# A change to a kernel

A Trainium2 kernel in raw Bass. Each change is traced through the code before it is run; then its result is given, and at the end why.

## The inputs

From the reference program:

~~~python
kernel_name = 'mk_xattn_ffn_d4_seqx_r8_213d5e'
~~~

The reference program's inputs, by name, type and shape:

~~~text
x: float32 [32, 64, 128]
ctx_1024: float32 [32, 64, 128]
mask_SxS2_ff0: float32 [64, 64]
L0_xattn_Lx: float32 [16, 128, 64]
L0_xattn_Ly: float32 [16, 128, 64]
L0_xattn_Lo: float32 [1, 16, 1, 64]
L0_xattn_Tx: float32 [16, 128, 64]
L0_xattn_Ty: float32 [16, 128, 64]
L0_xattn_To0: float32 [1, 16, 1, 64]
L0_xattn_To1: float32 [1, 1, 128]
L0_ffn_Wqkv: float32 [6, 128, 3072]
L0_ffn_q_scale: float32 [6, 64]
L0_ffn_k_scale: float32 [6, 64]
L0_ffn_Wo: float32 [6, 1024, 128]
L0_ffn_ln_g: float32 [6, 128]
L0_ffn_ln_b: float32 [6, 128]
L0_ffn_W1: float32 [6, 128, 682]
L0_ffn_b1: float32 [6, 682]
L0_ffn_W2: float32 [6, 341, 128]
L0_ffn_b2: float32 [6, 128]
L1_xattn_w_q: float32 [128, 128]
L1_xattn_b_q: float32 [128]
L1_xattn_w_k: float32 [128, 128]
L1_xattn_b_k: float32 [128]
L1_xattn_w_v: float32 [128, 128]
L1_xattn_b_v: float32 [128]
L1_xattn_w_out: float32 [128, 128]
L1_xattn_b_out: float32 [128]
L1_ffn_weight: float8_e4m3fn [128, 128]
L1_ffn_weight_scale: float32 []
L1_ffn_bias: float32 [128]
L2_xattn_Wq: float32 [128, 128]
L2_xattn_Wk: float32 [128, 128]
L2_xattn_Wv: float32 [128, 128]
L2_xattn_Wo: float32 [128, 128]
L2_xattn_bo: float32 [128]
L2_ffn_Wfc_s: float32 [128, 512]
L2_ffn_bfc_s: float32 [512]
L2_ffn_Wproj_s: float32 [512, 128]
L2_ffn_bproj_s: float32 [128]
L2_ffn_Wr: float32 [128, 8]
L2_ffn_Wfc: float32 [8, 128, 512]
L2_ffn_bfc: float32 [8, 512]
L2_ffn_Wproj: float32 [8, 512, 128]
L2_ffn_bproj: float32 [8, 128]
L3_xattn_Wq: float32 [128, 128]
L3_xattn_bq: float32 [128]
L3_xattn_Wk: float32 [128, 128]
L3_xattn_bk: float32 [128]
L3_xattn_Wv: float32 [128, 128]
L3_xattn_bv: float32 [128]
L3_xattn_Wo: float32 [128, 128]
L3_xattn_bo: float32 [128]
L3_ffn_Wp: float32 [128, 128]
L3_ffn_sim_matrix: float32 [8, 128]
L3_ffn_temperature: float32 []
L3_ffn_W1: float32 [8, 128, 512]
L3_ffn_b1: float32 [8, 512]
L3_ffn_W2: float32 [8, 512, 128]
L3_ffn_b2: float32 [8, 128]
~~~

## The kernel

This version passes the check below. Parts that the changes do not touch are left out, as marked.

~~~python
from contextlib import ExitStack
import numpy as np
import concourse.bass as bass
from concourse import mybir
F32 = mybir.dt.float32
BF16 = mybir.dt.bfloat16
I32 = mybir.dt.int32
ALU = mybir.AluOpType
ACT = mybir.ActivationFunctionType
AX = mybir.AxisListType
P = 128
SEQ = 64
TILES = 16
HEADS, HD = 16, 64
PAIRS = HEADS // 2
# ... lines 16 to 23 left out
def build(nc, a, out):
    ctx = ExitStack()
    with ctx:
# ... lines 27 to 54 left out
        k.qT = sb("qT", [P, 2, PAIRS, P])
        k.kT = sb("kT", [P, 2, PAIRS, P])
# ... lines 57 to 59 left out
        k.probT = sb("probT", [P, PAIRS, P])
        k.oT = sb("oT", [P, PAIRS, 2, P])
# ... lines 62 to 68 left out
        k.py = pb("py", [P, 512])
# ... lines 70 to 73 left out
        k.a_ty = k.a_ty.rearrange("p (h n) -> p h n", h=PAIRS)
        k.a_lo = sb("a_lo", [P, PAIRS])
        k.a_to0 = sb("a_to0", [P, PAIRS])
# ... lines 77 to 79 left out
        k.b_wo = sb("b_wo", [P, PAIRS, P])
# ... lines 81 to 109 left out
        k.s_v = sb("s_v", [P, 2, 2, PAIRS, 2, 9])
# ... lines 111 to 199 left out
        k.pT_psum = sem("pT_psum", PHANTOM)
# ... lines 201 to 274 left out
        k.d.exp = sem("small_exp", PHANTOM)
        k.d.biased = sem("small_biased")
        k.d.rden = sem("small_rden", PHANTOM)
        k.d.pT_psum = sem("small_pT_psum", PHANTOM)
# ... lines 279 to 346 left out
def scores_tensor(pe, k, s):
    for h in range(PAIRS):
# ... lines 349 to 370 left out
def softmax_shift_vector(dve, k, T, s, logits):
    dve.tensor_reduce(by_pair(k.top[:, s, :]), logits, AX.X, ALU.max).then_inc(k.top_ready, 1)
    dve.wait_ge(k.top_ready, T + 1)
    for i, (heads, shifted) in enumerate(zip(HALVES, (k.low_shifted, k.shifted))):
        dve.tensor_tensor(by_pair(k.logit[:, s, heads, :]), logits[:, 4 * i:4 * i + 4, :, :],
                          by_pair(k.top[:, s, heads])[:, :, :, None].broadcast_to([P, PAIRS // 2, 2, SEQ]),
# ... lines 377 to 442 left out
def layers_tensor(pe, k):
# ... lines 444 to 454 left out
    def cross_queries(g):
# ... lines 456 to 460 left out
        for h in range(PAIRS):
# ... lines 462 to 464 left out
    def cross_keys(g):
# ... lines 466 to 471 left out
        for h in range(PAIRS):
# ... lines 473 to 495 left out
    def cross_rows(g):
# ... lines 497 to 501 left out
        for h in range(PAIRS):
            mm = pe.matmul(k.py[:, 0:P], k.oT[:, h, g % 2, :], k.a_ty[:, h, :], start=(h == 0), stop=(h == PAIRS - 1))
# ... lines 504 to 512 left out
    def queries(g):
        T, d = FIRST + g, g // TILES
        if g < TILES:
            pe.wait_ge(k.z_ready, g // 4 + 1)
        else:
            pe.wait_ge(k.z_fed, (g - TILES) // 4 + 1)
        pe.wait_ge(k.bq_loaded, 32 * (d + 1))
        if g > 1:
            pe.wait_ge(k.qT_ready, T - 1)
        elif g:
            pe.wait_ge(k.q_turned, T)
        else:
            pe.wait_ge(k.qT_ready, T)
        for c in range(2):
            mm = pe.matmul(k.w0[:, 512 * c:512 * c + 512], shifted_rows(k, g % TILES),
                           k.b_wqkv[:, 512 * c:512 * c + 512], start=True, stop=True)
        mm.then_inc(k.q_psum, 1)
    def values(g):
        T, t, d = FIRST + g, g % TILES, g // TILES
        pe.wait_ge(k.bv_loaded, 16 * (d + 1))
        pe.wait_ge(k.oT_ready, T - 1)
        for b in range(2):
            for p in range(2):
                mm = pe.matmul(k.w2[64 * p:64 * p + 64, 512 * b:512 * b + 512], k.z[:, 2 * t + b, :],
                               k.b_wqkv[:, 2048 + 512 * p:2560 + 512 * p], start=True, stop=True)
        mm.then_inc(k.v_psum, 1)
# ... lines 539 to 546 left out
    def rows(p, g):
# ... lines 548 to 555 left out
        row_heads(p, range(PAIRS - AFTER))
    def rows_end(p):
        row_heads(p, range(PAIRS - AFTER, PAIRS)).then_inc(k.row_psum, 1)
    def row_heads(p, heads):
        for h in heads:
            mm = pe.matmul(k.py[:, 0:2 * P], k.b_wo[:, h, :], k.oT[:, h, :, :].rearrange("p a n -> p (a n)"),
                           start=(h == 0), stop=(h == PAIRS - 1))
        return mm
    def turn_queries(g, more):
# ... lines 565 to 570 left out
        for h in range(PAIRS):
# ... lines 572 to 574 left out
    def turn_keys(g, more):
# ... lines 576 to 581 left out
        for h in range(PAIRS):
# ... lines 583 to 585 left out
    def turn_probs(g, more):
        T, s = FIRST + g, g % 2
        if more:
            pe.wait_ge(k.v_ready, T + 2)
        pe.wait_ge(k.prob_ready, T + 1)
        for h in range(PAIRS):
            mm = pe.transpose(k.w2[:, h * P:(h + 1) * P],
                              k.prob[:, s, 2 * h:2 * h + 2, :].rearrange("p a m -> p (a m)"), k.ident[:, :])
        mm.then_inc(k.pT_psum, 1)
    def scores(g):
# ... lines 596 to 598 left out
        for p in range(2):
            r = slice(64 * p, 64 * p + 64)
            for b in range(2):
                pe.matmul(k.w1[64 * b:64 * b + 64, 512 * p:512 * p + 512], k.ident16[r, r],
                          k.band16[r, None, :].broadcast_to([SEQ, PAIRS, SEQ]), start=True, stop=False,
                          skip_group_check=True)
        for h in range(PAIRS):
# ... lines 606 to 697 left out
    def end_of_layers():
# ... lines 699 to 701 left out
        turn_probs(STEPS - 1, False)
# ... lines 703 to 728 left out
    for g in range(-TILES, STEPS + 1):
        this, before, before2 = stages_of(g)
# ... lines 731 to 733 left out
        elif this:
            queries(g)
# ... lines 736 to 747 left out
        elif before:
            values(g - 1)
# ... lines 750 to 765 left out
        if before and g >= 1:
# ... lines 767 to 769 left out
        if before2 and g != 2 - TILES:
            turn_probs(g - 2, before)
        if before and g >= 1:
# ... lines 773 to 779 left out
        if g == 2 - TILES:
            turn_probs(g - 2, before)
# ... lines 782 to 786 left out
        if before and g >= 1:
# ... lines 788 to 790 left out
def layers_scalar(act, k):
# ... lines 792 to 821 left out
    def turned_probs(g):
        act.wait_ge(k.pT_psum, FIRST + g + 1)
        act.copy(k.probT[:, :, :], k.w2[:, :]).then_inc(k.pT_ready, 1)
# ... lines 825 to 828 left out
    def end_of_layers():
# ... lines 830 to 835 left out
        turned_probs(g)
# ... lines 837 to 855 left out
    for g in range(-TILES, STEPS + 1):
        T, s = FIRST + g, g % 2
        this, before, before2 = stages_of(g)
# ... lines 859 to 878 left out
        if before:
# ... lines 880 to 888 left out
        if before and g >= 1:
# ... lines 890 to 893 left out
        if before2:
            turned_probs(g - 2)
        if before and g >= 1:
# ... lines 897 to 911 left out
def layers_vector(dve, k):
# ... lines 913 to 922 left out
    def query_bias(g):
# ... lines 924 to 926 left out
        dve.tensor_tensor(k.qT[:, g % 2, :, :], k.w0[:, :].rearrange("p (h n) -> p h n", n=P),
                          k.a_lo[:, :, None].broadcast_to([P, PAIRS, P]), ALU.add).then_inc(k.qT_ready, 1)
    def cross_mask(g):
# ... lines 930 to 934 left out
        dve.tensor_tensor(logits.rearrange("p h a m -> p a h m"),
                          k.w1[:, :].rearrange("p (a h m) -> p a h m", a=2, m=SEQ),
                          k.a_mask[:, None, None, :].broadcast_to([P, 2, PAIRS, SEQ]), ALU.add).then_inc(k.masked, 1)
# ... lines 938 to 950 left out
    def output_bias(g):
# ... lines 952 to 954 left out
        dve.tensor_tensor(k.oT[:, :, g % 2, :], k.w2[:, :].rearrange("p (h n) -> p h n", n=P),
                          k.a_to0[:, :, None].broadcast_to([P, PAIRS, P]), ALU.add).then_inc(k.oT_ready, 1)
# ... lines 957 to 1025 left out
        n, t, W = WORK_AT[W]
# ... lines 1027 to 1029 left out
        n, t, W = WORK_AT[0]
# ... lines 1031 to 1065 left out
    for g in range(-TILES, STEPS + 1):
        T, s = FIRST + g, g % 2
        this, before, before2 = stages_of(g)
# ... lines 1069 to 1129 left out
def layers_gpsimd(pool, k):
# ... lines 1131 to 1160 left out
    for g in range(-TILES, STEPS + 1):
        T, s = FIRST + g, g % 2
        this, before, before2 = stages_of(g)
        if before and g >= 1:
# ... lines 1165 to 1181 left out
    for W in range(2):
# ... lines 1183 to 1241 left out
LEAD = 16
END_SLOTS = 2
# ... lines 1244 to 1246 left out
SLOTS = LEAD + JOBS + 2
# ... lines 1248 to 1253 left out
NUMBER = {(n, t): W for n, t, W in WORK_AT.values()}
# ... lines 1255 to 1260 left out
def job_at(u):
    J = u - LEAD
# ... lines 1263 to 1267 left out
def block(e, q):
    return LEAD + (QUADS * NE[0] + NE[1] * q if e else NE[0] * q)
# ... lines 1270 to 1278 left out
def ring_uses():
# ... lines 1280 to 1299 left out
    for r, (u, use) in enumerate(uses):
        bank = 2
        if u >= LEAD:
# ... lines 1303 to 1310 left out
def on_w0(W):
    return W % 2 == 1 and END_SLOTS < W < LEAD - 3
def logits_bank(k, W):
    return k.w0 if on_w0(W) else k.w1
def earlier_in_bank(W):
    return max((w for w in range(W) if on_w0(w) == on_w0(W)), default=None)
def gated_before(J):
    return sum(job_at(LEAD + j)[2] < 8 for j in range(J))
def merged_tensor(pe, k, layers_in_slot):
# ... lines 1320 to 1322 left out
    def claim(use):
# ... lines 1324 to 1327 left out
        elif bank < 2:
            pe.wait_ge(d.pT_ready, PHANTOM + max(W for W in range(len(WORKS)) if on_w0(W)) + 1)
# ... lines 1330 to 1347 left out
        mm = pe.matmul(acc, k.m_proj[:, x, c, :], k.m_hid[J % 2][:, c, :], start=(c == 0), stop=(c == 3))
# ... lines 1349 to 1373 left out
                pe.matmul(w[:, 8 * j:8 * j + 8], k.m_projT[:, j * P:(j + 1) * P], k.m_simT[:, :], start=True, stop=True)
                mm = pe.matmul(w[:, 32 + j:33 + j], k.m_sq[:, j * P:(j + 1) * P], k.onescol[:, :], start=True, stop=True)
        mm.then_inc(k.ring_full, 1)
    def gates(e, q):
        pe.wait_ge(k.gate_ready, e * QUADS + q + 1)
        w = claim(("gates", e, q))
        for j in range(4):
            mm = pe.transpose(w[0:NE[e], j * P:(j + 1) * P], k.m_gate[:, 4 * q + j, 0:NE[e]], k.ident[:, :])
        mm.then_inc(k.ring_full, 1)
    def sim():
        pe.wait_ge(k.sim_scaled, 1)
        pe.transpose(claim(("sim", 1, 0))[:, 0:8], k.m_sim[:, :], k.ident[0:8, 0:8]).then_inc(k.ring_full, 1)
    def front_rows(u):
        return (k.w2[:, 0:144], k.w2[:, 256:384]) if u < LEAD else (k.py[:, 2 * P:2 * P + 144], k.pt[:, P:2 * P])
    def turn_x(W, u):
        pe.wait_ge(k.norm.normed, PHANTOM + W + TILES + 1)
        pe.wait_ge(d.q_ready, started(u))
        pe.wait_ge(d.v_ready, started(u))
        pe.wait_ge(d.oT_ready, started(u - 2))
        if u == 0:
            pe.wait_ge(k.xn_ready, LAST)
        pe.transpose(k.pt[:, 0:P], k.normed[:, W % 2, :], k.ident[:, :]).then_inc(d.xT_psum, 1)
    def attend(W, u):
        pe.wait_ge(d.pT_ready, PHANTOM + W + 1)
        if u >= LEAD:
            pe.wait_ge(d.k8_ready, started(u))
        pe.wait_ge(d.oT_ready, started(u - 2))
        pe.wait_ge(d.updated, started(u - 2))
        o = front_rows(u)[0]
        for h in range(PAIRS):
            for b in range(2):
                mm = pe.matmul(o[64 * b:64 * b + 64, 18 * h:18 * h + 18], k.probT[:, h, 64 * b:64 * b + 64],
                               k.s_v[:, W % 2, b, h, :, :].rearrange("p a d -> p (a d)"), start=True, stop=True)
        mm.then_inc(d.o_psum, 1)
    def scores(W):
        s, w, earlier = W % 2, logits_bank(k, W), earlier_in_bank(W)
        pe.wait_ge(d.q_ready, PHANTOM + W + 1)
        pe.wait_ge(d.k8_ready, PHANTOM + W + 1)
        if earlier is not None:
            pe.wait_ge(d.pT_ready, PHANTOM + earlier + 1)
        elif on_w0(W):
            pe.wait_ge(k.back_added, QUADS)
        else:
            pe.wait_ge(k.back_added, 2)
        for b in range(2):
            for g in range(2):
                r = slice(64 * g, 64 * g + 64)
                mm = pe.matmul(w[64 * b:64 * b + 64, 512 * g:512 * g + 512], k.s_qT[r, s, 64 * b:64 * b + 64],
                               k.s_k8[r, s, :, 64 * b:64 * b + 64], start=True, stop=True)
        mm.then_inc(d.s_psum, 1)
    def turn_rows(W, u):
        pe.wait_ge(d.rows, PHANTOM + W + 1)
        if u >= LEAD:
            pe.wait_ge(d.xT_ready, started(u + 1))
            pe.wait_ge(d.q_ready, started(u))
            pe.wait_ge(d.v_ready, started(u))
        pe.transpose(front_rows(u)[1], k.s_rows[:, :], k.ident[:, :]).then_inc(d.o_turned, 1)
    def keys(n, t, W, u):
        pe.wait_ge(k.ctx_loaded[W % 2], 16 * (W // 2) + 16 + 128)
        pe.wait_ge(d.updated, started(u - 2))
        if u == 0:
            pe.wait_ge(k.row_added, STEPS // 2)
        if u >= LEAD:
            pe.wait_ge(d.rows, started(u - 1))
        pe.matmul(k.py[:, 0:P], k.s_w[:, n, 1, :], k.ctxT[:, W % 2, :], start=True, stop=True).then_inc(d.k_psum, 1)
    def values(n, W, u):
        s = W % 2
        pe.wait_ge(d.xT_ready, PHANTOM + W + 1)
        if u >= LEAD:
            pe.wait_ge(d.oT_ready, started(u - 1))
        for p in range(2):
            for b in range(2):
                mm = pe.matmul(k.pt[64 * p:64 * p + 64, 64 * b:64 * b + 64], k.ctxT[:, s, 64 * b:64 * b + 64],
                               k.s_w[:, n, 2, 64 * p:64 * p + 64], start=True, stop=True)
        mm.then_inc(d.v_psum, 1)
    def queries(n, W):
        if n == 2:
            pe.wait_ge(k.quant.done, 1)
        pe.matmul(k.pt[:, 2 * P:3 * P], k.s_w[:, n, 0, :], k.xT[:, W % 2, :], start=True, stop=True).then_inc(d.q_psum, 1)
    def rows(n, W, u):
# ... lines 1454 to 1468 stand in the diff
        pe.matmul(k.w2[:, 512:1024], k.ident[:, :], k.s_w[:, 0, :, :].rearrange("p a n -> p (a n)"),
                  start=True, stop=True)
# ... lines 1471 to 1486 stand in the diff
        if u > END_SLOTS:
# ... lines 1488 to 1499 stand in the diff
        for j in range(4):
            mm = pe.transpose(w[:, j * P:(j + 1) * P], k.f_q[:, j, :], k.ident16[:, :])
        mm.then_inc(k.ring_full, 1)
    def product(q):
        pe.wait_ge(k.f.weight, 1)
        pe.wait_ge(k.ring_read, RING["quantised", q] + 1)
        w = claim(("product", q))
        for j in range(4):
            mm = pe.matmul(w[:, j * P:(j + 1) * P], k.f_qT[:, j, :], k.f_w[:, :], start=True, stop=True)
        mm.then_inc(k.ring_full, 1)
    for u in range(SLOTS):
        work, before, before2 = work_at(u), work_at(u - 1), work_at(u - 2)
        job, last = job_at(u), job_at(u - 1)
        if u < LEAD:
            front_slot(u, work, before, before2)
            if u in TURN_AT:
                turn_quad(*TURN_AT[u])
        else:
            if job:
                hidden(job, 0)
            if work:
                turn_x(work[2], u)
            if job:
                hidden(job, 1)
            if u in PRODUCT_AT:
                turn_quantised(PRODUCT_AT[u])
            if u in TAIL_AT:
                tail(*TAIL_AT[u])
            if before2:
                attend(before2[2], u)
            if before:
                scores(before[2])
            if job:
                hidden(job, 2)
            if before2:
                turn_rows(before2[2], u)
            if work:
                keys(*work, u)
            if job:
                hidden(job, 3)
            if work:
                values(work[0], work[2], u)
                queries(work[0], work[2])
            if u in GATES_TURN_AT:
                gates(*GATES_TURN_AT[u])
            if u in TURN_AT:
                turn_quad(*TURN_AT[u])
            if last:
                output(last, 0)
                output(last, 1)
            if before2:
                rows(before2[0], before2[2], u)
            if last:
                output(last, 2)
                output(last, 3)
            if before:
                turn_probs(before[2])
        if u in PRODUCT_AT:
            product(PRODUCT_AT[u])
        if u in RAW_AT:
            raw(RAW_AT[u])
        if u in LOGITS_AT:
            logits(*LOGITS_AT[u])
        if u == SIM_AT:
            sim()
def merged_scalar(act, k, layers_in_slot):
    d = k.d
    def full(use):
        act.wait_ge(k.ring_full, RING[use] + 1)
        return ring(k, use)
    def gelu(job, c):
        e, q, x, i, J = job
        if c == 0 and J > 1:
            act.wait_ge(k.out_done, J - 1)
        w = full(("hidden", J, c))
        act.activation(k.m_hid[J % 2][:, c, :], w, (ACT.Gelu_apprx_tanh, ACT.Gelu)[e],
                       bias=(k.m_bfc, k.m3_bfc)[e][:, x, c:c + 1]).then_inc(k.ring_read, 1)
    def turned_x(W):
        act.wait_ge(d.xT_psum, PHANTOM + W + 1)
        act.copy(k.xT[:, W % 2, :], k.pt[:, 0:P]).then_inc(d.xT_ready, 1)
    def turned_rows(n, W, u):
        turned = k.w2[:, 256:384] if u < LEAD else k.pt[:, P:2 * P]
        act.wait_ge(d.o_turned, PHANTOM + W + 1)
        act.wait_ge(d.y_psum, PHANTOM + W)
        act.activation(k.s_oT[:, :], turned, ACT.Identity, bias=k.s_cols[:, n, 2:3]).then_inc(d.oT_ready, 1)
    def front(n, W):
        s = W % 2
        act.wait_ge(d.q_psum, PHANTOM + W + 1)
        act.wait_ge(d.v_psum, PHANTOM + W + 1)
        act.wait_ge(d.o_psum, PHANTOM + W - 1)
        act.activation(k.s_qT[:, s, :], k.pt[:, 2 * P:3 * P], ACT.Identity, bias=k.s_cols[:, n, 0:1]).then_inc(d.q_ready, 1)
        for p in range(2):
            last = act.copy(k.s_v[64 * p:64 * p + 64, s, :, :, p, 0:8],
                            k.pt[64 * p:64 * p + 64, 0:P].rearrange("p (b h d) -> p b h d", b=2, d=8))
        last.then_inc(d.v_ready, 1)
    def exp(n, W):
        act.wait_ge(d.shifted, PHANTOM + W + 1)
        act.activation(k.prob[:, W % 2, :, :], k.logit[:, W % 2, :, :], ACT.Exp,
                       scale=(8 ** -0.5, 1.0, 8 ** -0.5)[n]).then_inc(d.exp, 1)
    def turned_probs(W):
        act.wait_ge(d.pT_psum, PHANTOM + W + 1)
        act.wait_ge(d.o_psum, PHANTOM + W)
        act.copy(k.probT[:, :, :], logits_bank(k, W)[:, :]).then_inc(d.pT_ready, 1)
    def fresh_normalise(t, W):
        n, s = k.fresh, W % 2
        act.wait_ge(n.lowered, W + 1)
        act.activation(k.y[:, t, :], k.x[:, t, :], ACT.Identity, bias=n.below[:, s, :],
                       scale=n.roots[:, s, :]).then_inc(n.normed, 1)
    def turned_quantised(q):
        turned = full(("quantised", q))[:, 0:256].bitcast(BF16)
        act.copy(k.f_qT[:, :, :], turned).then_inc(k.ring_read, 1)
    def quad_exp(e, q):
        act.wait_ge(k.gate_below, e * QUADS + q + 1)
        rows = k.m_exp[:, 4 * q:4 * q + 4, :]
        act.activation(rows, rows, ACT.Exp).then_inc(k.gate_exp, 1)
    def gelu_table(u):
        job = job_at(u + 1)
        if job:
            act.preload_act_table_set(("gelu_apprx_tanh_and_others", "gelu_and_others")[job[0]])
    for u in range(SLOTS):
        work, before, before2 = work_at(u), work_at(u - 1), work_at(u - 2)
        job = job_at(u)
        if job:
            gelu(job, 0)
        if work:
            turned_x(work[2])
        if work_at(u - 3):
            fresh_normalise(*work_at(u - 3)[1:])
        if job:
            gelu(job, 1)
        if u in PRODUCT_AT and u >= LEAD:
            turned_quantised(PRODUCT_AT[u])
        if job:
            gelu(job, 2)
        if before2 and u >= LEAD:
            turned_rows(before2[0], before2[2], u)
# ... lines 1636 to 1652 stand in the diff
            act.copy(k.m_gateT[0:NE[e], 512 * q:512 * q + 512], full(("gates", e, q))[0:NE[e], :]).then_inc(k.ring_read, 1)
        if u in TURN_AT:
            e, q = TURN_AT[u]
            act.copy(k.m_xT[:, q, :], full(("turn", e, q))).then_inc(k.ring_read, 1)
        if u in GATES_AT:
            quad_exp(*GATES_AT[u])
        if before and u >= LEAD:
            exp(before[0], before[2])
        if (before and u >= LEAD) or u in GATES_AT or u == LEAD - 1:
            gelu_table(u)
        if before and u >= LEAD:
            turned_probs(before[2])
        if u in PRODUCT_AT:
            q = PRODUCT_AT[u]
            act.wait_ge(k.f.done, q)
            act.copy(k.f_prod, full(("product", q))).then_inc(k.ring_read, 1)
        if u in RAW_AT:
            w = full(("raw", 1, RAW_AT[u]))
            act.copy(k.m_projT[:, :], w)
            act.activation(k.m_sq[:, :], w, ACT.Square).then_inc(k.ring_read, 1)
        if u in LOGITS_AT:
            e, q = LOGITS_AT[u]
            n = 36 if e else 32
            act.copy(k.m_raw[:, 0:n], full(("logits", e, q))[:, 0:n]).then_inc(k.ring_read, 1)
        if u == SIM_AT:
            act.copy(k.m_simT[:, :], full(("sim", 1, 0))[:, 0:8]).then_inc(k.ring_read, 1)
def merged_vector(dve, k, layers_in_slot):
    d = k.d
    def shift(W):
        s, T = W % 2, PHANTOM + W
        logits = logits_bank(k, W)[:, :].rearrange("p (h m) -> p h m", m=SEQ)
        dve.wait_ge(d.s_psum, T + 1)
        dve.tensor_reduce(k.top[:, s, :], logits, AX.X, ALU.max).then_inc(d.top, 1)
        dve.wait_ge(d.top, T + 1)
        dve.tensor_tensor(k.logit[:, s, :, :], logits, k.top[:, s, :, None].broadcast_to([P, HEADS, SEQ]),
                          ALU.subtract).then_inc(d.shifted, 1)
    def scale_rows(W, u):
        s, T = W % 2, PHANTOM + W
        o = (k.w2[:, 0:144] if u < LEAD else k.py[:, 2 * P:2 * P + 144]).rearrange("p (h d) -> p h d", d=9)
        dve.wait_ge(d.o_psum, T + 1)
        dve.reciprocal(k.rden[:, s, :], o[:, :, 8]).then_inc(d.rden, 1)
        dve.wait_ge(d.rden, T + 1)
        dve.wait_ge(d.o_turned, T)
        dve.tensor_tensor(k.s_rows[:, :].rearrange("p (h d) -> p h d", d=8), o[:, :, 0:8],
                          k.rden[:, s, :, None].broadcast_to([P, HEADS, 8]), ALU.mult).then_inc(d.rows, 1)
    def keys(n, W):
        s = W % 2
        dve.wait_ge(d.k_psum, PHANTOM + W + 1)
        dve.scalar_tensor_tensor(out=k.s_k8[:, s, :, :], in0=k.py[:, None, 0:P].broadcast_to([P, 8, P]),
                                 scalar=k.s_cols[:, n, 1:2], in1=k.member[:, :, None].broadcast_to([P, 8, P]),
                                 op0=ALU.add, op1=ALU.mult).then_inc(d.k8_ready, 1)
    def add_rows(t, W):
        dve.wait_ge(d.y_psum, PHANTOM + W + 1)
        dve.wait_ge(d.biased, W + 1)
        dve.tensor_tensor(k.x[:, t, :], k.x[:, t, :], k.py[:, P:2 * P], ALU.add).then_inc(d.updated, 1)
    def fresh_stats(t, W):
        dve.wait_ge(d.updated, PHANTOM + W + 1)
        if W > 1:
            dve.wait_ge(k.fresh.lowered, W - 1)
        stats_vector(dve, k, k.fresh, PHANTOM + W + TILES, W % 2, k.x[:, t, :])
    def stats(n, t, W):
        if n == 0:
            dve.wait_ge(k.back_added, t // 4 + 1)
        if n == 1:
            dve.wait_ge(k.f.done, t // 4 + 1)
        if n == 2:
            dve.wait_ge(k.acc_added, t // 4 + 1)
        stats_vector(dve, k, k.norm, PHANTOM + W + TILES, W % 2, k.x[:, t, :])
    def normalise(t, W):
        dve.wait_ge(d.xT_psum, PHANTOM + W - 1)
        normalise_vector(dve, k, k.norm, PHANTOM + W + TILES, W % 2, k.x[:, t, :],
                         k.normed[:, W % 2, :]).then_inc(k.norm.normed, 1)
    def apply(job):
        e, q, x, i, J = job
        out, bias, g = k.w2[:, 0:512], (k.m_bcol, k.m3_bcol)[e][:, x:x + 1], gated_before(J)
        if J == 0:
            dve.wait_ge(k.e2_loaded, 16 * EXPERT2_LOADS)
        if e and J == NE[0] * QUADS:
            dve.wait_ge(k.e3_loaded, 16 * EXPERT3_LOADS)
        if i == 0:
# ... lines 1733 to 1753 left out
    def rank(e, q):
        tiles = slice(4 * q, 4 * q + 4)
        lg, wide, pairs = k.m_logit[:, tiles, :], [P, 4, 8], [P, 4, 8, 8]
# ... lines 1757 to 1769 left out
        dve.tensor_tensor(split(greater), lg[:, :, None, :].broadcast_to(pairs), lg[:, :, :, None].broadcast_to(pairs),
                          ALU.is_gt)
        link(dve, k, dve.tensor_tensor(split(equal), lg[:, :, None, :].broadcast_to(pairs),
                                       lg[:, :, :, None].broadcast_to(pairs), ALU.is_equal))
# ... lines 1774 to 1814 left out
    for u in range(SLOTS):
        work, before, before2, after = work_at(u), work_at(u - 1), work_at(u - 2), work_at(u + 1)
# ... lines 1817 to 1822 left out
        if after and u >= LEAD:
            normalise(after[1], after[2])
        if before2 and u >= LEAD:
            scale_rows(before2[2], u)
        if before:
            shift(before[2])
        if after and u < LEAD:
            normalise(after[1], after[2])
        if before2 and u < LEAD:
# ... lines 1832 to 1834 left out
        if work:
            keys(work[0], work[2])
# ... lines 1837 to 1849 left out
def merged_gpsimd(pool, k):
# ... lines 1851 to 1872 left out
    for u in range(SLOTS):
        work, before2, after = work_at(u), work_at(u - 2), work_at(u + 1)
        if work:
            biased(*work)
# ... lines 1877 to 1884 left out
def merged_sync(sp, k, a, gates, out):
    rows = out.rearrange("(t p) d -> p t d", p=P)
    def spread(J):
        e, q, x, i, J = job_at(LEAD + J)
# ... lines 1889 to 1901 left out
    for u in range(SLOTS + 1):
        work = work_at(u)
        if work:
            W = work[2]
# ... lines 1906 to 1908 left out
        if u == END_SLOTS + 2:
# ... lines 1910 to 1917 left out
        for g, J in enumerate(gated):
            e, q = job_at(LEAD + J)[0:2]
            free = LEAD + gated[g - SPREAD] + 2 if g >= SPREAD else 0
# ... lines 1921 to 2037 left out
def layout(i):
# ... lines 2039 to 2045 left out
    a["a_tx"] = n["L0_xattn_Tx"].reshape(PAIRS, 2, P, HD).transpose(2, 1, 0, 3).reshape(P, 2, 512)
    a["a_ty"] = n["L0_xattn_Ty"].reshape(4, 2, 2, P, HD).transpose(1, 4, 2, 0, 3).reshape(P, PAIRS, P)
    a["a_lo"] = n["L0_xattn_Lo"].reshape(PAIRS, P).T
    a["a_to0"] = n["L0_xattn_To0"].reshape(4, 2, 2, HD).transpose(1, 3, 2, 0).reshape(P, PAIRS)
    a["a_to1"] = n["L0_xattn_To1"].reshape(1, P)
    wqkv = n["L0_ffn_Wqkv"].reshape(DEPTH, P, 3, PAIRS, 2, HD)
# ... lines 2052 to 2066 left out
    heads_apart = (lambda w: w.reshape(P, PAIRS, 2, 8).transpose(0, 2, 1, 3).reshape(P, P))
# ... lines 2068 to 2103 left out
~~~

## The check

Each version is built for the chip and then run in the instruction-level simulator with its race detector on. The run must end, and the outputs must be finite and agree with the reference within bounds. A version can fail by a data race, a semaphore race, a deadlock, NaN or inf, wrong values, a read of memory that it has not written, or a refusal by the build. The simulator fills memory that was never written with NaN and refuses most reads of bytes that still belong to an earlier tile.

## Change 1, to the kernel above

~~~diff
--- before.py
+++ after.py
@@ -1454,15 +1454,13 @@
         pe.wait_ge(d.oT_ready, PHANTOM + W + 1)
         pe.wait_ge(d.k8_ready, started(u + 1))
         pe.matmul(k.py[:, P:2 * P], k.s_oT[:, :], k.s_w[:, n, 3, :], start=True, stop=True).then_inc(d.y_psum, 1)
-    def turn_pairs(W, pairs):
+    def turn_probs(W):
         w = logits_bank(k, W)
         pe.wait_ge(d.exp, PHANTOM + W + 1)
-        for h in pairs:
+        for h in range(PAIRS):
             mm = pe.transpose(w[:, h * P:(h + 1) * P],
                               k.prob[:, W % 2, 2 * h:2 * h + 2, :].rearrange("p a m -> p (a m)"), k.ident[:, :])
-        return mm
-    def turn_probs(W):
-        turn_pairs(W, range(PAIRS)).then_inc(d.pT_psum, 1)
+        mm.then_inc(d.pT_psum, 1)
     def occupy():
         if claimed:
             pe.wait_ge(k.ring_read, claimed[-1] + 1)
@@ -1471,16 +1469,19 @@
     def front_slot(u, work, before, before2):
         if work:
             turn_x(work[2], u)
+        if before2 and u <= END_SLOTS + 1:
+            turn_probs(before2[2])
         if before:
             scores(before[2])
         layers_in_slot(u, "scores")
+        if before2 and u > END_SLOTS + 1:
+            turn_probs(before2[2])
         if work:
             keys(*work, u)
+            values(work[0], work[2], u)
+            queries(work[0], work[2])
         if before2:
             attend(before2[2], u)
-        if work:
-            values(work[0], work[2], u)
-            queries(work[0], work[2])
         if u in PRODUCT_AT:
             turn_quantised(PRODUCT_AT[u])
         layers_in_slot(u, "end")
@@ -1488,12 +1489,10 @@
             occupy()
         if before2:
             turn_rows(before2[2], u)
-        if before:
-            turn_pairs(before[2], range(PAIRS // 2))
         if before2:
             rows(before2[0], before2[2], u)
-        if before:
-            turn_pairs(before[2], range(PAIRS // 2, PAIRS)).then_inc(d.pT_psum, 1)
+        if before and u == LEAD - 1:
+            turn_probs(before[2])
     def turn_quantised(q):
         pe.wait_ge(k.f.quantised, q + 1)
         w = claim(("quantised", q))[:, 0:256].bitcast(BF16)
@@ -1636,17 +1635,19 @@
         if job:
             gelu(job, 3)
         layers_in_slot(u, "turned x")
+        if before2 and u < LEAD:
+            turned_probs(before2[2])
         if work:
             front(work[0], work[2])
         layers_in_slot(u, "front")
         if u < LEAD:
             if u in PRODUCT_AT:
                 turned_quantised(PRODUCT_AT[u])
-            if before:
-                exp(before[0], before[2])
             if before2:
                 turned_rows(before2[0], before2[2], u)
             if before:
+                exp(before[0], before[2])
+            if before and u == LEAD - 1:
                 turned_probs(before[2])
         if u in GATES_TURN_AT:
             e, q = GATES_TURN_AT[u]
~~~

### Trace

1. The diff by hunk.
   - Tensor queue: `turn_pairs` goes, and `turn_probs(W)` does all eight transposes into `logits_bank(k, W)` with one `d.pT_psum` increment.
   - `front_slot`: `turn_probs(before2)` comes before `scores` for u <= 3 and after it for u > 3. `values`/`queries` move ahead of `attend`.
   - The end of `front_slot`: the two half turns of `before` go, leaving a whole `turn_probs(before)` at u == 15.
   - Scalar queue: `turned_probs(before2)` moves ahead of `front` for u < 16. `exp(before)` goes behind `turned_rows`, and `turned_probs(before)` stays only at u == 15.
   - Touched, among others: w0, w1, `probT`, `prob`, pt and w2 columns 0:144; `pT_psum`, `pT_ready`, `exp`, `o_psum`.

2. Is each work turned exactly once? A work in slot v of the lead has scores in v+1 and its turn in v+2. The work that is `before` at u = 15 is turned at the end of 15. The work that is `before2` at 15 is turned in 15 too, but earlier. Slot 16 takes the other path, which turns its own `before`. The scalar queue has the same split: `before2` at every u < 16, plus `before` at 15. Counts on `pT_psum` and `pT_ready` therefore rise by one per work in order, and `PHANTOM + W + 1` stays right.

3. First trips, W = u. Banks from `W % 2 == 1 and END_SLOTS < W < LEAD - 3`: works 0, 1, 2 on w1, 3 on w0, 4 on w1, 5 on w0, and so on to 11 on w0; 12 and everything later on w1.
   - u = 2: `turn_probs(0)` waits for `exp` of 0, issued in scalar slot 1. `scores(1)` then waits for `pT_ready` of 0, which scalar slot 2 gives before `front`. `turned_probs(0)` waits `o_psum` at `PHANTOM + 0`, already there.
   - u = 3: `turn_probs(1)`, then `scores(2)`, same pattern. `turned_probs(1)` needs `attend(0)`, issued in slot 2.
   - u = 4: `scores(3)` on w0 has no earlier work there and waits `back_added`; `turn_probs(2)` on w1 follows. The switch at END_SLOTS + 1 matches this bank change.

4. Could the scalar "turned x" piece of the earlier layers, ahead of `turned_probs(0)`, need the tensor "scores" piece, behind `scores(1)`? `layers_in_slot` is left out; nothing printed shows such a wait.

5. Middle trip, u = 6. `scores(5)` on w0 waits for `pT_ready` of 3, turned in slot 5. `turn_probs(4)` then writes w1, whose logits were read by `shift(4)`; `exp(4)` waits for `d.shifted`, and the turn waits for `d.exp`, so vector reads of w1 are over. The two works lie in different banks, so the later turn does not overwrite fresh scores.

6. Upper end. Were there no empty slot, slot 14 would hold `scores(13)`, on w1, with earlier work 12 also on w1 and turned only behind it: the tensor queue would block itself. Does work 13 get its scores inside the lead? `WORK_AT` and `work_at` are left out. The printed parts point to gaps: `WORK_AT` is read by `.values()` with W stored beside n and t, and the waits count with `started(u)` instead of u. Stats of n = 1 wait on `f.done`, a product that itself follows the quad's n = 0 works, which leaves room for empty slots in the lead.

7. The bound in `on_w0` fits two empty slots. Then the scores of W fall in slot W + 3 late in the lead, and the last scored in slot 15 is 12; `W < LEAD - 3` is exactly W <= 12. Slot 15 then does `scores(12)` on w1 with earlier 10 already turned, `turn_probs(11)` on w0, and at the end `turn_probs(12)`. Slot 16 does `scores(13)` on w1 after 12 is turned. Two banks are called for by just this late turn. The printed lines do not prove the gaps, so this remains the main risk.

8. Does `attend` behind `values`/`queries` close a cycle? Scalar `front(W)` waits `o_psum` at `PHANTOM + W - 1`, with dense slots that is `attend(u - 2)` of this slot. That attend waits for `pT_ready` of u-2, which `turned_probs` now gives before `front`. `values` and `queries` need `xT_ready`, which is earlier on the scalar queue. The chain is acyclic: turn, copy, attend, front.

9. `s_v` half `W % 2`: `front(u)` rewrites the half read by `attend(u - 2)`, and the `o_psum` wait guards it. `probT` is rewritten by `turned_probs(W)` only after `o_psum >= PHANTOM + W`, that is, after `attend(W - 1)`. `keys`, `turn_rows` and `rows` keep their waits.

10. PSUM banks: `values` and `queries` write pt after `xT_ready` says the copy of `pt[:, 0:P]` is done; old q and v reads are behind the `turn_x` waits on `q_ready` and `v_ready`. `attend` writes w2 columns 0:144 under `oT_ready` and `updated`, as printed. Copies of w0/w1 by the scalar engine wait for `pT_psum`, which sits on the last transpose; the Trainium skill's tensor engine page states that matmuls complete in program order, so one increment covers all eight.

11. `exp(before)` behind `turned_rows(before2)`: `turned_rows` needs `o_turned`, from `turn_rows` this slot, which needs `d.rows` from `scale_rows`, which needs `attend`. None waits for this slot's `exp(before)`, first needed in slot u+1, or at the end of 15 behind `rows`, whose `oT_ready` comes from `turned_rows`. No cycle. `prob[:, W % 2]` rewritten by `exp(W)` was read by the turn of W-2, which `turned_probs(W - 2)` waited for earlier on the same scalar queue, or in the preceding slot.

12. The ring's first claim of w0 waits for `pT_ready` of the largest work on w0, 11. The scalar queue copies it in the lead, so the claim is served.

13. Forecast: the printed waits order every moved access. The riskiest is the turn behind `scores` in the other bank, closed by `on_w0` and the `pT_ready` wait in `scores`, provided that work 13 is scored after the lead. If the lead has no empty slots, a deadlock in slot 14 is the failure. A pass is the more probable result.

Verdict before the run: it passes the check (chance of passing: 69 in 100).

### Result

The version deadlocked.

~~~text
DeadlockException: Deadlock detected!
simulate(): machine quiescent with 46 timeline(s) still parked — deadlock:
  core 0 I-15697: parked on SemWait { wait: SyncWait { sync_type: semaphore, id: 209, ant_name: Some("small_pT_ready"), wait_mode: sem_ge_imm, wait_value: Some(15), wait_reg: None }, receive_overhead_ns: 29 }
  core 0 I-22654: parked on SemWait { wait: SyncWait { sync_type: semaphore, id: 208, ant_name: Some("small_pT_psum"), wait_mode: sem_ge_imm, wait_value: Some(15), wait_reg: None }, receive_overhead_ns: 4 }
  core 0 I-234: parked on SemWait { wait: SyncWait { sync_type: semaphore, id: 198, ant_name: Some("small_v_psum"), wait_mode: sem_ge_imm, wait_value: Some(17), wait_reg: None }, receive_overhead_ns: 0 }
  core 0 I-29092: parked on SemWait { wait: SyncWait { sync_type: semaphore, id: 202, ant_name: Some("small_s_psum"), wait_mode: sem_ge_imm, wait_value: Some(16), wait_reg: None }, receive_overhead_ns: 7 }
  core 0 I-29094: pa
~~~

## Trying a fix

Step 6 found it, and step 13 names slot 14. With `PHANTOM` likely 2, `small_pT_ready` at 15 is `scores(13)` waiting for work 12, `small_pT_psum` at 15 is `turned_probs(12)`, and `small_s_psum` at 16 is `shift(13)`. The test `u > END_SLOTS + 1` must follow banks.

~~~diff
--- before.py
+++ after.py
@@ -1470,10 +1470,11 @@
         if work:
             turn_x(work[2], u)
-        if before2 and u <= END_SLOTS + 1:
+        turn_first = before and before2 and on_w0(before[2]) == on_w0(before2[2])
+        if turn_first:
             turn_probs(before2[2])
         if before:
             scores(before[2])
         layers_in_slot(u, "scores")
-        if before2 and u > END_SLOTS + 1:
+        if before2 and not turn_first:
             turn_probs(before2[2])
         if work:
~~~

In slots 14 and 15, works 12, 13 and 14 share w1, so the older work is now turned before the new scores. The copy stands ahead of `front` on the scalar queue and needs only the preceding slot's `attend`. Slots 2 to 13 keep their order, and each work is still turned once. Left-out vector or ring waits in the last two lead slots could hide a second cycle or a race; slot 3 already completes the same pattern. Chance of passing: 82 in 100.

The patched version passed the check.

The pass bears out the blocked pair, and the check found no second fault behind it; the patched version was not run on a chip. It cures: `turn_first` reorders only pairs on one bank, giving up the late turn there, in slots 14 and 15 if no slot is empty, as the try took from left-out lines. "needs only the preceding slot's `attend`" is false: the copy also waits for `d.pT_psum`. "must follow banks" overstates: a slot bound could serve too.

## Why change 1 failed

The rule comes from the code: a wait must not precede, on its own in-order queue, the instruction that leads to its increment. `scores` ahead of the older work's turn is safe only if the two works use different banks. Before the change the halves of `turn_pairs` for `before` closed each front slot, so the turn always stood ahead of the next scores.

A chip would hang too. The tensor engine page has matmuls start in program order, and the hang page names unsatisfiable waits as a cause (not run).

The trace in hindsight. Step 6 reached the fault: "the tensor queue would block itself". Its next claim, "The printed parts point to gaps", was unsupported: `.values()` and `started(u)` allow empty slots but place none inside the lead. Step 7 then set against it "The bound in `on_w0` fits two empty slots", an assumption made with `WORK_AT` unseen, though it kept this as the main risk. Its "Two banks are called for by just this late turn" is also false: the kernel before the change already used both banks without a late turn.

Step 3 had taken W = u, and with it the threshold `u > END_SLOTS + 1` covers only the lower end, where works 0, 1 and 2 share w1. The upper end, `W < LEAD - 3`, has no counterpart in the new branch. One empty slot ahead of both works would only have moved `scores(13)` to slot 15, still in `front_slot`; two there, or one between works 12 and 13, were needed to escape. Step 13 named the deadlock in slot 14 as the alternative; that was the outcome to forecast. Slot 14 itself is inferred, since the message gives no slot.

To carry over. When a change moves a bank's consumer behind the next producer on the same in-order queue, run the bank function at both ends of its range, and look for adjacent works in one bank. Do not close a deadlock found that way with a schedule gap that no printed line shows.
